# Group norm, two attention stages, layer norms and gated experts over batches

A Trainium2 kernel in raw Bass, and a series of changes to it. Each change is traced through the code, then its result is given.

A Python class `Steps` lists the work of four sections, `first`, `head`, `body` and `last`; `body` runs in a loop over the remaining batches and carries the expert steps of the batch before. Every engine walks the same step list and emits its own part of each step. PE writes scores into the alternating PSUM banks of `ps_one` and `ps_two`, ScalarE turns them into `probs`, and PE accumulates values and row sums in the two banks of `ps_acc`, which ScalarE and VectorE read at each `norm`. Order between engines comes only from semaphores: `events` numbers the uses of each kind, and `Section.value` turns a number into the count to wait for.

## The inputs

The reference program's inputs, by name, type and shape:

~~~text
x: float32 [8, 256, 32, 32]
L0_conv_norm_w: float32 [256]
L0_conv_norm_b: float32 [256]
L0_conv_qkv_w: float32 [768, 256]
L0_conv_qkv_b: float32 [768]
L0_conv_proj_w: float32 [256, 256]
L0_conv_proj_b: float32 [256]
L1_attn_W_K: float32 [256, 256]
L1_attn_b_K: float32 [256]
L1_attn_W_Q: float32 [256, 256]
L1_attn_b_Q: float32 [256]
L1_attn_W_V: float32 [256, 256]
L1_attn_b_V: float32 [256]
L1_attn_W_O: float32 [256, 256]
L1_attn_b_O: float32 [256]
L1_ffn_expert_sel: float32 [32, 256]
L1_ffn_keys: float32 [32, 256, 64]
L1_ffn_values: float32 [32, 64, 256]
~~~

## The kernel

This version passes the check below. Parts that the changes do not touch are left out, as marked.

~~~python
from contextlib import ExitStack
import numpy as np
import concourse.bass as bass
from concourse import mybir
ACT = mybir.ActivationFunctionType
ALU = mybir.AluOpType
AX_X = mybir.AxisListType.X
F32 = mybir.dt.float32
F32R = mybir.dt.float32r
BF16 = mybir.dt.bfloat16
P = 128
HALF = 512
HEADS_PER_GROUP = 4
MASKED = -1.0e30
def spread(main, side):
    out, done = [], 0
    for n, step in enumerate(main):
        out.append(step)
        upto = len(side) * (n + 1) // len(main)
        out += side[done:upto]
        done = upto
    return out
def rows_later(steps, by=2):
    out, held = [], []
    for s in steps:
        if s[0] == "row":
            held.append([s, by])
            continue
        out.append(s)
        for h in held:
            h[1] -= 1
        out += [h[0] for h in held if h[1] == 0]
        held = [h for h in held if h[1] > 0]
    return out + [h[0] for h in held]
class Steps:
    def __init__(self, tiles, halves, channel_tiles, expert_tiles):
        self.tiles, self.halves, self.groups, self.experts = tiles, halves, channel_tiles, expert_tiles
    def qk(self, st, g, halves=None):
        out = []
        for hf in range(self.halves) if halves is None else halves:
            out += [("qk", st, g, "q", hf), ("qk", st, g, "k", hf), ("stack", st, g, hf)]
        return out
    def v(self, st):
        return [("v", st, n) for n in range(self.tiles // 2)]
    def top(self, st, g, hf):
        per_half = self.tiles // self.halves
        out = []
        for j in range(HEADS_PER_GROUP):
            out += [("top", st, g, j, i) for i in range(per_half * hf, per_half * (hf + 1))] + [("row", st, g, j, hf)]
        return out
    def mix(self, st, g, hf, wide):
        last = self.tiles // self.halves * (hf + 1) if st else self.tiles
        return [("mix", st, g, hf, k, wide) for k in range(last)]
    def out(self, st, hf):
        return [("out", st, hf, ct) for ct in range(self.groups)]
    def first(self):
        return [("stats",), ("gn",), ("split", 0), ("split", 1)] + self.qk(0, 0) + self.v(0)[:2]
    def experts_of(self, tops):
        ups = [("up", hf, j) for hf in range(self.halves) for j in range(self.experts)]
        steps = spread(ups, tops) if tops else ups
        at = steps.index(("up", 0, self.experts - 1)) + 1
        behind = at + 2 if tops else at
        return steps[:at] + [("lower", 0)] + steps[at:behind] + [("down", 0)] + steps[behind:] + [("lower", 1)]
    def batch(self, experts):
        tops = rows_later(self.top(0, 0, 0) + self.top(0, 0, 1) + self.top(0, 1, 0) + self.top(0, 1, 1))
        if experts:
            steps = self.qk(0, 1, [0]) + [("logits",)] + self.v(0)[2:] + self.qk(0, 1, [1]) + [("inputs",)]
            steps += tops[:3] + [("turn",)] + tops[3:10] + self.experts_of(tops[10:])
        else:
            steps = self.v(0)[2:] + self.qk(0, 1) + tops
        a, b, c, d = (self.mix(0, g, hf, True) for hf in (0, 1) for g in (0, 1))
        steps += a[:1] + ([("down", 1)] if experts else []) + a[1:] + b[:1] + [("norm", 0, 0, 0), b[1], ("div", 0, 0, 0), b[2], ("fin", 0, 0, 0)] + b[3:]
        steps += c[:1] + [("norm", 0, 1, 0), c[1], ("div", 0, 1, 0), c[2], ("fin", 0, 1, 0), c[3]] + self.out(0, 0)
        steps += [c[4], ("lna", 0, 0), c[5], ("lnb", 0, 0), c[6], c[7], ("parts", 0)]
        steps += d[:1] + [("norm", 0, 0, 1), d[1]] + self.qk(1, 0, [0]) + [("div", 0, 0, 1), d[2], ("fin", 0, 0, 1)]
        t = rows_later(self.top(1, 0, 0))
        steps += d[3:5] + spread(d[5:8] + self.v(1)[:2], t)
        e, f, g, h = (self.mix(1, g, hf, hf == g) for hf in (0, 1) for g in (0, 1))
        t = rows_later(self.top(1, 1, 0))
        steps += e[:1] + [("norm", 0, 1, 1)] + self.qk(1, 1, [0]) + [("div", 0, 1, 1), e[1], e[2], ("fin", 0, 1, 1)]
        steps += [e[3]] + t[:3] + self.out(0, 1) + t[3:8] + [("lna", 0, 1)] + t[8:]
        steps += f[:1] + [("norm", 1, 0, 0), ("lnb", 0, 1), f[1], f[2], ("parts", 1), ("div", 1, 0, 0)]
        steps += self.qk(1, 0, [1]) + [("fin", 1, 0, 0)] + self.v(1)[2:]
        steps += spread([f[3]] + self.qk(1, 1, [1]), rows_later(self.top(1, 0, 1)))
        m = [g[1], ("div", 1, 1, 0), g[2], ("fin", 1, 1, 0)] + g[3:]
        t = rows_later(self.top(1, 1, 1))
        steps += g[:1] + [("norm", 1, 1, 0)] + spread(m[:-1], t[:-1]) + [m[-1], t[-1]]
        steps += h[:1] + [("norm", 1, 0, 1), h[1], ("div", 1, 0, 1), h[2], ("fin", 1, 0, 1), ("stats",), h[3]]
        steps += self.out(1, 0) + [("gn",), h[4], ("lna", 1, 0), h[5], ("split", 0), ("lnb", 1, 0), h[6], h[7]]
        steps += [("norm", 1, 1, 1), ("div", 1, 1, 1)] + self.qk(0, 0, [0]) + [("fin", 1, 1, 1)] + self.v(0)[:2]
        steps += self.out(1, 1)
        steps += [("split", 1), ("lna", 1, 1)] + self.qk(0, 0, [1]) + [("lnb", 1, 1)]
        return steps
    def last(self):
        return [("logits",), ("inputs",), ("turn",)] + self.experts_of([]) + [("down", 1)]
LINKS = {"stats": 3, "gn": 8, "div": 2, "lna": 1, "lnb": 5, "logits": 5}
N_CONSTS = 15
def events(steps):
    kinds = {}
    def add(kind, key):
        kinds.setdefault(kind, {})[key] = len(kinds.get(kind, {})) + 1
    turn = {"one": 0, "two": 0}
    def use(bank, key):
        add(f"{bank}{turn[bank] % 2}", key)
        turn[bank] += 1
    for s in steps:
        kind = s[0]
        add(kind, s)
        if kind in ("gn", "qk", "v", "out", "lna", "lnb", "logits", "turn", "up"):
            use("one", s)
        if kind == "mix":
            for n in range(2 if s[5] else HEADS_PER_GROUP):
                use("two" if s[5] else "one", s + (n,))
        if kind in ("top", "row"):
            use("two", s)
        if kind in ("norm", "down"):
            add("acc", s)
        if kind in ("split", "parts", "inputs"):
            add("acts", s)
        if kind == "stack":
            add(f"stacks{s[2]}{s[3]}", s[:3])
        for n in range(LINKS.get(kind, 0)):
            add("link", s + (n,))
    return kinds
def kernel_body(nc: bass.Bass, x, mats, vecs, norm_wb, sel_t, experts, out, w_dram):
    B, C, T = x.shape
    E = sel_t.shape[2]
    H = experts.shape[0] * P // E
    CT = C // P
    NH = T // HALF
    TT = T // P
    PH = HALF // P
    G = HEADS_PER_GROUP
    HD = P // G
    MID = 3 * HD
    ET = E * H // P
    EPT = P // H
    RING = 4
    SCALE = float(HD) ** -0.5
    NORM_GROUP = C // 32
    STACK = 16 * 3
    assert NH == 2 and ET * NH % RING == 0 and 4 * C == T
    plan = Steps(TT, NH, CT, ET)
    SECTIONS = {"first": plan.first(), "head": plan.batch(False), "body": plan.batch(True), "last": plan.last()}
    EVENTS = {name: events(steps) for name, steps in SECTIONS.items()}
    BEFORE = {"first": [], "head": ["first"], "body": ["first", "head"], "last": ["first", "head"]}
    class Section:
        def __init__(self, name, it=None):
            self.name, self.it = name, it
            self.steps, self.no = SECTIONS[name], EVENTS[name]
        def total(self, name, kind):
            return len(EVENTS[name].get(kind, {}))
        def value(self, kind, n, each=1):
            n += sum(self.total(b, kind) for b in BEFORE[self.name])
            if self.name == "body":
                return ((self.it - 1) * self.total("body", kind) + n) * each
            if self.name == "last":
                return ((B - 1) * self.total("body", kind) + n) * each
            return n * each
        def any(self, kind, n):
            value = n + sum(self.total(b, kind) for b in BEFORE[self.name])
            return value + ((B - 1) * self.total("body", kind) if self.name == "last" else 0) > 0
        def bank(self, u):
            return next((b, self.no[b][u]) for b in ("one0", "one1", "two0", "two1") if u in self.no.get(b, {}))
    def cols(st, i):
        return P * (i + 1) if st else T
    def first(st, hf, k):
        return max(0, P * (k - PH * hf)) if st else 0
    def last_tile(st, hf):
        return (PH * (hf + 1) if st else TT) - 1
    def last_mix(sec, s):
        _, st, g, hf = s
        return next(m for m in sec.no["mix"] if m[1:5] == (st, g, hf, last_tile(st, hf)))
    def half(hf):
        return slice(HALF * hf, HALF * hf + HALF)
    with ExitStack() as ctx:
        def sb(name, shape, dt=F32):
            return ctx.enter_context(nc.sbuf_tensor(name, shape, dt))
        def sem(name):
            return ctx.enter_context(nc.semaphore(name))
        w_hi = sb("w_hi", [P, 8, CT, C], F32R)
        w_lo = sb("w_lo", [P, 8, CT, C], F32R)
# ... lines 183 to 191 left out
        block_w = sb("block_w", [P, P])
        ones32 = sb("ones32", [P, HD])
        x_in = sb("x_in", [P, CT, T])
        x_res = sb("x_res", [P, CT, T])
# ... lines 196 to 206 left out
        rsum = sb("rsum", [P, HALF])
        o_sb = sb("o_sb", [P, HALF])
        var_sb = sb("var_sb", [P, HALF])
        rstd = sb("rstd", [P, HALF])
        st6 = sb("st6", [P, CT, NH, 6])
        mv = sb("mv", [P, CT, 2])
        small = sb("small", [P, 8, CT, 2])
        expert_sb = sb("expert_sb", [P, RING, CT * P + C])
        pad_sel = sb("pad_sel", [P, TT, E + 8])
        top8 = sb("top8", [P, TT, 8])
        w_turn = sb("w_turn", [P, NH, P])
        rtmp = squares[:, 0, :]
        w_tok = squares[:, 0, 0:TT * E].rearrange("p (i e) -> p i e", e=E)
        rest = squares[:, 1, 0:TT * (E + 8)].rearrange("p (i e) -> p i e", e=E + 8)
        gated = probs[:, 0, :, :]
        keys_parts = nat[:, 0, :].rearrange("p (r c) -> p r c", r=4)
        vals_parts = nat[:, 1, :].rearrange("p (r c) -> p r c", r=4)
        gated_hi = nat[:, 2, :].rearrange("p (r t) -> p r t", r=2)
        gated_lo = nat[:, 3, :].rearrange("p (r t) -> p r t", r=2)
        gate_bc = probs[:, 1, :, :]
        ps_two = ctx.enter_context(nc.psum_tensor("ps_two", [P, 2, T], F32))
        ps_one = ctx.enter_context(nc.psum_tensor("ps_one", [P, 2, HALF], F32))
        ps_acc = ctx.enter_context(nc.psum_tensor("ps_acc", [P, 2, HALF], F32))
        passed = sem("passed")
        passed_too = sem("passed_too")
        consts = sem("consts")
        fills = sem("fills")
        weights_in = sem("weights_in")
        weights_hi = sem("weights_hi")
        weights_lo = sem("weights_lo")
# ... lines 237 to 248 left out
        ln_root = sem("ln_root")
        xn_ready = sem("xn_ready")
        acts_hi = sem("acts_hi")
        acts_lo = sem("acts_lo")
        nat_hi_ready = sem("nat_hi_ready")
        stacked = [[[sem(f"stacked{g}_{hf}_{j}") for j in range(G)] for hf in range(NH)] for g in range(CT)]
        v_ready = sem("v_ready")
        row_ready = sem("row_ready")
        mixed = sem("mixed")
        acc_read = sem("acc_read")
        out_read = sem("out_read")
        att_ready = sem("att_ready")
        att_hi = sem("att_hi")
        att_lo = sem("att_lo")
        squared = sem("squared")
        gates = sem("gates")
        gates_out = sem("gates_out")
        gate_in = [sem(f"gate_in{n}") for n in range(RING)]
        expert_in = [sem(f"expert_in{n}") for n in range(RING)]
# ... lines 268 to 275 left out
        def f(ap):
            return ap.bitcast(F32)
        def run(eng, emit):
            emit(Section("first"), None)
            emit(Section("head"), 0)
            with eng.Fori(1, B) as it:
                emit(Section("body", it), it)
            emit(Section("last"), B)
        block = ctx.enter_context(nc.Block())
        @block.sync
        def _(sp):
# ... lines 287 to 292 left out
            def emit(sec, it):
                def hold(semaphore, kind, n, each=1):
                    sp.wait_ge(semaphore, sec.value(kind, n, each))
                    sp.sem_inc(passed, 1)
                def read(u):
                    b, n = sec.bank(u)
                    hold(bank_read[b], b, n)
# ... lines 300 to 332 left out
            last = Section("last")
            sp.wait_ge(gates_out, last.value("turn", 1, 16 * TT))
            for hf in range(NH):
                sp.wait_ge(stored[hf], last.value("turn", 1, 16))
        @block.gpsimd
        def _(pool):
# ... lines 339 to 344 left out
            pool.memset(mean_w[:], 1.0 / C).then_inc(consts, 1)
            pool.memset(ones32[:], 1.0).then_inc(consts, 1)
            pool.wait_ge(consts, 8)
            for m, value in ((ident, 1.0), (ident_bf, 1.0), (minus_bf, -1.0)):
# ... lines 349 to 362 left out
            def emit(sec, it):
                def hold(semaphore, kind, n, each=1):
                    pool.wait_ge(semaphore, sec.value(kind, n, each))
                    pool.sem_inc(passed_too, 1)
                def load_expert(m):
                    pool.dma_start(expert_sb[:, m % RING, :], experts[m % ET]).then_inc(expert_in[m % RING], 16)
                def load_gates(m):
                    hf, j = divmod(m, ET)
                    row = w_dram[EPT * j:EPT * j + EPT, half(hf)]
                    pool.dma_start(gate_bc[:, m % RING, :],
                                   bass.AP(row.tensor, row.offset, [[T, EPT], [0, H], [1, HALF]])
                                   ).then_inc(gate_in[m % RING], 16)
                def lower(m, upper_parts, parts, c, lowered):
                    pool.wait_ge(upper_parts, sec.value("up", m + 1))
                    pool.tensor_tensor(parts[:, 2 + m % 2, :], expert_sb[:, m % RING, c:c + C],
                                       f(parts[:, m % 2, :]), ALU.subtract).then_inc(lowered, 1)
# ... lines 379 to 407 left out
        def _(pe):
            def split(acc, lhs, rhs, start, stop):
                (lh, ll), (rh, rl) = lhs, rhs
                pe.matmul(acc, lh, rh, start=start, stop=False)
                pe.matmul(acc, lh, rl, start=False, stop=False)
                return pe.matmul(acc, ll, rh, start=False, stop=stop)
            def parts(m, k, lo, hi):
                return w_hi[:, m, k, lo:hi], w_lo[:, m, k, lo:hi]
            def expert(both, m, n):
                return both[:, m % 2, P * n:P * n + P], both[:, 2 + m % 2, P * n:P * n + P]
            def acts(k, lo, hi):
                return act_hi[:, k, lo:hi], act_lo[:, k, lo:hi]
            def emit(sec, it):
                def bank(u):
                    b, n = sec.bank(u)
                    if sec.any(b, n - 1):
                        pe.wait_ge(bank_read[b], sec.value(b, n - 1))
                    return (ps_one if b[:3] == "one" else ps_two)[:, int(b[3]), :]
                def filled(mm, u):
                    mm.then_inc(bank_full[sec.bank(u)[0]], 1)
                def read(u):
                    b, n = sec.bank(u)
                    pe.wait_ge(bank_read[b], sec.value(b, n))
                def maxima(s):
                    _, st, g, j, hf = s
                    u = ("top", st, g, j, PH * hf + PH - 1)
                    others = [("top", st, g, j, i) for i in range(PH * hf, PH * hf + PH - 1)]
                    others = [o for o in others if sec.bank(o)[0] != sec.bank(u)[0]]
                    return others[-1:] + [u]
                def times_values(s):
                    _, st, g, hf, k, wide = s
                    a = first(st, hf, k)
                    n = 2 if wide else G
                    read(s + (n - 2,))
                    read(s + (n - 1,))
                    if k == 0:
                        if g == 0:
                            pe.wait_ge(v_ready, sec.value("v", sec.no["v"][("v", st, (last_tile(st, hf) - 1) // 2)]))
                        if sec.any("acc", sec.no["acc"][("norm", st, g, hf)] - 1):
                            pe.wait_ge(acc_read, sec.value("acc", sec.no["acc"][("norm", st, g, hf)] - 1))
                        if sec.any("norm", sec.no["norm"][("norm", st, g, hf)] - 1):
                            pe.wait_ge(out_read, sec.value("norm", sec.no["norm"][("norm", st, g, hf)] - 1))
                    for j in range(G):
                        c = P * g + HD * j
                        pe.matmul(ps_acc[HD * j:HD * j + HD, 0, a:HALF], v_sb[:, k, c:c + HD],
                                  probs[:, sec.no["mix"][s] % 2, j, a:HALF],
                                  start=(k == 0), stop=(k == last_tile(st, hf)))
                def sums(s):
                    _, st, g, hf, k, _ = s
                    a = first(st, hf, k)
                    for j in range(G):
                        mm = pe.matmul(ps_acc[HD * j:HD * j + HD, 1, a:HALF], ones32[:],
                                       probs[:, sec.no["mix"][s] % 2, j, a:HALF],
                                       start=(k == 0), stop=(k == last_tile(st, hf)))
                    mm.then_inc(mixed, 1)
                def times_down(hf, j):
                    m = hf * ET + j
                    pe.wait_ge(gated_down, sec.value("up", m + 1))
                    pe.wait_ge(vals_down, sec.value("up", m + 1))
                    if j == 0:
                        pe.wait_ge(acc_read, sec.value("acc", sec.no["acc"][("down", hf)] - 1))
                    for ct in range(CT):
                        mm = split(ps_acc[:, ct, :], expert(vals_parts, m, ct), (gated_hi[:, m % 2, :], gated_lo[:, m % 2, :]),
                                   j == 0, j == ET - 1)
                    mm.then_inc(downed, 1)
                for s in sec.steps:
                    kind = s[0]
                    if kind == "gn":
                        pe.wait_ge(gn_stats, sec.value("gn", sec.no["gn"][s]))
                        filled(pe.matmul(bank(s)[:, 0:2 * CT], block_w[:],
                                         small[:, 0, :, :].rearrange("p k s -> p (k s)"),
                                         start=True, stop=True), s)
                    elif kind == "qk":
                        _, st, g, w, hf = s
# ... lines 482 to 499 left out
                    elif kind == "top":
# ... lines 501 to 507 left out
                        for c0 in range(0, n_keys, HALF):
# ... lines 509 to 512 left out
                            if diag:
                                mm = pe.matmul(acc[:, c1 - P:c1], ident_bf[:], mask_qk[:], start=False, stop=True)
                        filled(mm, s)
                    elif kind == "row":
                        _, st, g, j, hf = s
                        for u in maxima(s):
                            if sec.bank(u)[0] != sec.bank(s)[0]:
                                read(u)
                        acc = bank(s)
                        for i in range(PH * hf, PH * hf + PH):
                            mm = pe.matmul(acc[MID:MID + 1, P * i:P * i + P], tops[:, j, i:i + 1], minus_bf[:],
                                           start=True, stop=True)
                        filled(mm, s)
                    elif kind == "mix":
                        _, st, g, hf, k, wide = s
                        if k == 0:
                            pe.wait_ge(row_ready, sec.value("row", sec.no["row"][("row", st, g, G - 1, hf)]))
                        a = first(st, hf, k)
                        diag = st == 1 and k >= PH * hf
                        per = 2 if wide else 1
                        for n in range(G // per):
                            if n == G // per // 2 and k > 0:
                                times_values(("mix", st, g, hf, k - 1, wide))
                            u = s + (n,)
                            acc = bank(u)
                            for j in range(per * n, per * n + per):
                                at = acc[:, HALF * (j % per):HALF * (j % per) + HALF]
                                mm = pe.matmul(at[:, a:HALF], k_st[0:MID + 1, g, j, P * k:P * k + P],
                                               q_st[0:MID + 1, g, j, HALF * hf + a:HALF * hf + HALF],
                                               start=True, stop=not diag)
                                if diag:
                                    mm = pe.matmul(at[:, a:a + P], ident_bf[:], mask_kq[:], start=False, stop=True)
                            filled(mm, u)
                        if k > 0:
                            sums(("mix", st, g, hf, k - 1, wide))
                    elif kind == "norm":
                        _, st, g, hf = s
                        times_values(last_mix(sec, s))
                        sums(last_mix(sec, s))
                    elif kind == "out":
                        _, st, hf, ct = s
                        pe.wait_ge(att_lo, sec.value("fin", sec.no["fin"][("fin", st, CT - 1, hf)]))
                        acc = bank(s)
                        for k in range(CT):
                            mm = split(acc, parts(4 * st + 3, k, P * ct, P * ct + P),
                                       acts(k, HALF * hf, HALF * hf + HALF), k == 0, k == CT - 1)
                        filled(mm, s)
                    elif kind == "lna":
                        _, ln, hf = s
                        for ct in range(CT):
                            read(("out", ln, hf, ct))
                        acc = bank(s)
                        for k in range(CT):
                            mm = pe.matmul(acc, mean_w[:], x_res[:, k, half(hf)], start=(k == 0), stop=(k == CT - 1))
                        filled(mm, s)
                    elif kind == "lnb":
# ... lines 569 to 610 left out
        def _(act):
# ... lines 612 to 616 left out
            def emit(sec, it):
                def full(u):
                    b, n = sec.bank(u)
                    act.wait_ge(bank_full[b], sec.value(b, n))
                    return (ps_one if b[:3] == "one" else ps_two)[:, int(b[3]), :]
                def read(u):
                    b, n = sec.bank(u)
                    act.wait_ge(bank_read[b], sec.value(b, n))
                def done(ins, u):
                    ins.then_inc(bank_read[sec.bank(u)[0]], 1)
                def logarithms():
                    return sec.value("gn", gn_seen) + sec.value("lnb", lnb_seen) + sec.value("div", div_seen)
                def inverse_root(out_, var, ready):
                    act.activation(out_, var, ACT.Ln).then_inc(logged, 1)
                    act.wait_ge(logged, logarithms())
                    act.activation(out_, out_, ACT.Exp, scale=-0.5).then_inc(ready, 1)
                def upper_keys(m):
                    r = m % RING
                    act.wait_ge(expert_in[r], (sec.value("turn", 0) * (NH * ET // RING) + m // RING + 1) * 16)
                    act.copy(keys_parts[:, m % 2, :], expert_sb[:, r, 0:C]).then_inc(keys_up, 1)
                gn_seen = lnb_seen = div_seen = 0
                for s in sec.steps:
                    kind = s[0]
                    if kind == "gn":
                        gn_seen += 1
                        act.wait_ge(gn_var, sec.value("gn", gn_seen))
                        inverse_root(small[:, 5, :, 0], small[:, 4, :, 0], gn_root)
                    elif kind == "split":
                        hf = s[1]
                        act.wait_ge(xt_ready, sec.value("split", sec.no["split"][s]))
                        if sec.name != "first":
                            read(("out", 1, hf, CT - 1))
                        act.copy(act_hi[:, :, half(hf)], xt[:, :, :]).then_inc(acts_hi, 1)
                    elif kind == "qk":
                        _, st, g, w, hf = s
                        acc = full(s)
                        if w == "q":
                            other = 1 - g
                            n = {(0, 0): 2, (0, 1): 0, (1, 0): 1, (1, 1): 1}[(st, g)] if sec.name != "first" else 0
                            for j in range(G):
                                if sec.any(f"stacks{other}{hf}", n):
                                    act.wait_ge(stacked[other][hf][j], sec.value(f"stacks{other}{hf}", n, STACK))
                        m = 4 * st + "qk".index(w)
                        act.activation(nat[:, 2 * "qk".index(w), half(hf)], acc, ACT.Identity,
                                       bias=bias[:, m, g:g + 1]).then_inc(nat_hi_ready, 1)
                    elif kind == "v":
                        _, st, n = s
                        done(act.copy(v_sb[:, 2 * n:2 * n + 2, :].rearrange("p i c -> p (i c)"), full(s)), s)
                        b, number = sec.bank(s)
                        act.wait_ge(bank_read[b], sec.value(b, number))
# ... lines 667 to 672 left out
                                      ps_two[MID:MID + 1, int(b[3]), half(hf)]), s)
                        act.wait_ge(bank_read[b], sec.value(b, n))
                        act.sem_inc(row_ready, 1)
                    elif kind == "mix":
                        _, st, g, hf, k, wide = s
                        a = first(st, hf, k)
                        n = sec.no["mix"][s]
                        if sec.any("mix", n - 2):
                            act.wait_ge(mixed, sec.value("mix", n - 2))
                        if n <= 2 and sec.name == "body":
                            act.wait_ge(acc_read, sec.value("acc", sec.no["acc"][("down", NH - 1)]))
                        per = 2 if wide else 1
                        for i in range(G // per):
                            acc = full(s + (i,)).rearrange("p (g t) -> p g t", g=per)
                            done(act.activation(probs[:, n % 2, per * i:per * i + per, a:HALF], acc[:, :, a:HALF],
                                                ACT.Exp, scale=SCALE), s + (i,))
                    elif kind == "norm":
                        _, st, g, hf = s
                        act.wait_ge(mixed, sec.value("mix", sec.no["mix"][last_mix(sec, s)]))
                        if sec.any("norm", sec.no["norm"][s] - 1):
                            act.wait_ge(att_ready, sec.value("div", sec.no["norm"][s] - 1))
                        act.copy(o_sb[:], ps_acc[:, 0, :]).then_inc(out_read, 1)
                    elif kind == "div":
                        _, st, g, hf = s
                        if sec.any("lnb", lnb_seen):
                            act.wait_ge(xn_ready, sec.value("lnb", lnb_seen))
                        div_seen += 1
                        act.wait_ge(acc_read, sec.value("acc", sec.no["acc"][("norm",) + s[1:]]))
                        act.activation(rstd[:], rsum[:], ACT.Ln).then_inc(logged, 1)
                        act.wait_ge(logged, logarithms())
                        act.activation(rstd[:], rstd[:], ACT.Exp, scale=-1.0).then_inc(inverse, 1)
                    elif kind == "fin":
                        _, st, g, hf = s
                        act.wait_ge(att_ready, sec.value("div", sec.no["norm"][("norm",) + s[1:]]))
                        act.activation(act_hi[:, g, half(hf)], rsum[:], ACT.Identity,
                                       bias=bias[:, 4 * st + 2, g:g + 1]).then_inc(att_hi, 1)
# ... lines 709 to 715 left out
                    elif kind == "lnb":
# ... lines 717 to 719 left out
                        if sec.any("lnb", lnb_seen - 1):
                            act.wait_ge(xn_ready, sec.value("lnb", lnb_seen - 1))
                        act.wait_ge(att_ready, sec.value("div", div_seen))
                        inverse_root(rstd[:], var_sb[:], ln_root)
                    elif kind == "parts":
# ... lines 725 to 739 left out
                    elif kind == "up":
# ... lines 741 to 747 left out
                        act.copy(gated_hi[:, m % 2, :], gated[:, m % RING, :]).then_inc(gated_up, 1)
                        act.copy(vals_parts[:, m % 2, :], expert_sb[:, m % RING, C:2 * C]).then_inc(vals_up, 1)
                    elif kind == "logits":
                        done(act.activation(w_tok, full(s)[:, 0:TT * E].rearrange("p (i e) -> p i e", e=E),
# ... lines 752 to 754 left out
        def _(dve):
# ... lines 756 to 766 left out
            def emit(sec, it):
                def full(u):
                    b, n = sec.bank(u)
                    dve.wait_ge(bank_full[b], sec.value(b, n))
                    return (ps_one if b[:3] == "one" else ps_two)[:, int(b[3]), :]
                def read(u):
                    b, n = sec.bank(u)
                    dve.wait_ge(bank_read[b], sec.value(b, n))
                def done(ins, u):
                    ins.then_inc(bank_read[sec.bank(u)[0]], 1)
                def lower(m):
                    dve.wait_ge(gated_up, sec.value("up", m + 1))
                    dve.tensor_tensor(gated_lo[:, m % 2, :], gated[:, m % RING, :], f(gated_hi[:, m % 2, :]), ALU.subtract).then_inc(gated_down, 1)
                links = [0]
                def link(ins):
                    links[0] += 1
                    ins.then_inc(linked, 1)
                    dve.wait_ge(linked, sec.value("link", links[0]))
                def refine(y, var, tmp):
                    link(dve.tensor_tensor(tmp, var, y, ALU.mult))
                    link(dve.tensor_tensor(tmp, tmp, y, ALU.mult))
                    link(dve.tensor_scalar(tmp, tmp, -0.5, 1.5, ALU.mult, ALU.add))
                    link(dve.tensor_tensor(y, y, tmp, ALU.mult))
                for s in sec.steps:
                    kind = s[0]
                    if kind == "stats":
# ... lines 793 to 803 left out
                        dve.tensor_tensor(small[:, 0, :, 1], small[:, 1, :, 0], mv[:, :, 1],
                                          ALU.add).then_inc(gn_stats, 1)
                    elif kind == "gn":
                        n = sec.no["gn"][s]
# ... lines 808 to 813 left out
                        dve.tensor_scalar(small[:, 4, :, 0], small[:, 3, :, 1], 1e-5, None,
                                          ALU.add).then_inc(gn_var, 1)
                        dve.wait_ge(gn_root, sec.value("gn", n))
                        refine(small[:, 5, :, 0], small[:, 4, :, 0], small[:, 5, :, 1])
# ... lines 818 to 838 left out
                    elif kind == "qk":
# ... lines 840 to 843 left out
                        done(dve.scalar_tensor_tensor(out=nat[:, n + 1, half(hf)], in0=acc, scalar=bias[:, m, g:g + 1],
                                                      in1=f(nat[:, n, half(hf)]), op0=ALU.add,
                                                      op1=ALU.subtract), s)
                    elif kind == "top":
                        _, st, g, j, i = s
                        acc = full(s)
                        if i % PH == 0:
                            if sec.any("row", sec.no["row"][("row", st, g, j, i // PH)] - G):
                                dve.wait_ge(row_ready, sec.value("row", sec.no["row"][("row", st, g, j, i // PH)] - G))
                        done(dve.reduce_max(tops[:, j, i:i + 1], acc[:, 0:cols(st, i)], AX_X), s)
                    elif kind == "norm":
                        _, st, g, hf = s
                        dve.wait_ge(mixed, sec.value("mix", sec.no["mix"][last_mix(sec, s)]))
                        if sec.any("fin", sec.no["norm"][s] - 1):
                            dve.wait_ge(att_lo, sec.value("fin", sec.no["norm"][s] - 1))
                        dve.tensor_copy(rsum[:], ps_acc[:, 1, :]).then_inc(acc_read, 1)
                    elif kind == "div":
                        _, st, g, hf = s
                        dve.wait_ge(inverse, sec.value("div", sec.no["div"][s]))
                        link(dve.tensor_tensor(rsum[:], rsum[:], rstd[:], ALU.mult))
                        link(dve.scalar_tensor_tensor(out=rsum[:], in0=rsum[:], scalar=-2.0, in1=rstd[:],
                                                      op0=ALU.add, op1=ALU.mult))
                        dve.wait_ge(out_read, sec.value("div", sec.no["div"][s]))
                        dve.scalar_tensor_tensor(out=rsum[:], in0=o_sb[:], scalar=-1.0, in1=rsum[:],
                                                 op0=ALU.mult, op1=ALU.mult).then_inc(att_ready, 1)
                    elif kind == "fin":
                        _, st, g, hf = s
                        n = sec.no["fin"][s]
                        dve.wait_ge(att_ready, sec.value("div", n))
                        dve.wait_ge(att_hi, sec.value("fin", n))
                        dve.scalar_tensor_tensor(out=act_lo[:, g, half(hf)], in0=rsum[:],
                                                 scalar=bias[:, 4 * st + 2, g:g + 1],
                                                 in1=f(act_hi[:, g, half(hf)]),
                                                 op0=ALU.add, op1=ALU.subtract).then_inc(att_lo, 1)
                    elif kind == "out":
                        _, st, hf, ct = s
# ... lines 880 to 942 left out
                    elif kind == "down":
# ... lines 944 to 946 left out
                        dve.tensor_tensor(x_res[:, 1, half(hf)], ps_acc[:, 1, :], x_res[:, 1, half(hf)],
                                          ALU.add).then_inc(acc_read, 1)
                assert links[0] == len(sec.no.get("link", {})), (sec.name, links[0])
            run(dve, emit)
def next_batch(it, batches):
    return it + 1 if isinstance(it, int) else (it + 1) % batches
def kernel(**inputs):
# ... lines 954 to 957 left out
    T = Hh * Ww
    CT = C // P
# ... lines 960 to 968 left out
    E, _, H = keys.shape
    ET = E * H // P
    def by_partition(m):
        return np.moveaxis(m.reshape(m.shape[:-1] + (CT, P)), -1, 0)
# ... lines 973 to 984 left out
    args = [nc.dram_tensor(n, v.shape, mybir.dt.from_np(v.dtype), kind="ExternalInput").ap()
            for n, v in arrays.items()]
    out = nc.dram_tensor("out_dram", (B, C, T), F32, kind="ExternalOutput").ap()
    w_dram = nc.dram_tensor("gates_dram", (E, T), F32, kind="Internal").ap()
# ... lines 989 to 992 left out
~~~

## The check

Each version is built for the chip and then run in the instruction-level simulator with its race detector on. The run must end, and the outputs must be finite and agree with the reference within bounds. A version can fail by a data race (a PSUM bank conflict among them), a semaphore race, a deadlock, NaN or inf, wrong values, a read of memory that it has not written, or a refusal by the build. The simulator fills memory that was never written with NaN and refuses most reads of bytes that still belong to an earlier tile.

## Change 1, to the kernel above

~~~diff
--- before.py
+++ after.py
@@ -69,7 +69,7 @@
         else:
             steps = self.v(0)[2:] + self.qk(0, 1) + tops
         a, b, c, d = (self.mix(0, g, hf, True) for hf in (0, 1) for g in (0, 1))
-        steps += a[:1] + ([("down", 1)] if experts else []) + a[1:] + b[:1] + [("norm", 0, 0, 0), b[1], ("div", 0, 0, 0), b[2], ("fin", 0, 0, 0)] + b[3:]
+        steps += ([("down", 1)] if experts else []) + a + b[:1] + [("norm", 0, 0, 0), b[1], ("div", 0, 0, 0), b[2], ("fin", 0, 0, 0)] + b[3:]
         steps += c[:1] + [("norm", 0, 1, 0), c[1], ("div", 0, 1, 0), c[2], ("fin", 0, 1, 0), c[3]] + self.out(0, 0)
         steps += [c[4], ("lna", 0, 0), c[5], ("lnb", 0, 0), c[6], c[7], ("parts", 0)]
         steps += d[:1] + [("norm", 0, 0, 1), d[1]] + self.qk(1, 0, [0]) + [("div", 0, 0, 1), d[2], ("fin", 0, 0, 1)]
~~~

The change moves the `("down", 1)` step in `batch` from after the first `mix` step of `a` to before it. Two things are to be checked: whether every wait of `("down", 1)` is met by work that each engine issues before the first `mix`, and whether the `acc_read` wait on `n <= 2` still keeps the `probs` writes behind all uses of `gated` and `gate_bc`.

In `body`, `experts_of(tops[10:])` places every `up` step and `("lower", 1)` ahead of the changed line. `times_down` waits for `gated_down` and `vals_down` at `sec.value("up", m + 1)`, which counts `up` steps, and for `acc_read` at one less than its own number. Under `acc`, `("down", 0)` is 1, `("down", 1)` is 2 and the eight norms are 3 to 10, in either order. `down` takes no bank in `events`, so no bank number moves. The first `mix` gives PE scores and ScalarE exponentials; `times_down` awaits neither count. Its waits are met without that step.

The first two `mix` steps write `probs` slots 1 and 0, which are `gate_bc` and `gated`. ScalarE still waits there for `acc_read` at number 2. VectorE raises it in the same `down` step, with the same expert steps in front; only the first `mix` has left that stretch, and it uses neither view before this wait. The writes stay behind the experts. `head` has no `down`, and there `a` comes out in the same order.

Verdict: it passes the check.

Result: the version passed the check.

## Change 2, to the kernel above

This one passes the check and is taken as given; some later changes start from it.

~~~diff
--- before.py
+++ after.py
@@ -95,6 +95,8 @@
         return [("logits",), ("inputs",), ("turn",)] + self.experts_of([]) + [("down", 1)]
 LINKS = {"stats": 3, "gn": 8, "div": 2, "lna": 1, "lnb": 5, "logits": 5}
 N_CONSTS = 15
+def added_up(s):
+    return s[1] == 0 and s[4] < 7
 def events(steps):
     kinds = {}
     def add(kind, key):
@@ -224,6 +226,7 @@
         gated_hi = nat[:, 2, :].rearrange("p (r t) -> p r t", r=2)
         gated_lo = nat[:, 3, :].rearrange("p (r t) -> p r t", r=2)
         gate_bc = probs[:, 1, :, :]
+        psums = expert_sb[:, :, :]
         ps_two = ctx.enter_context(nc.psum_tensor("ps_two", [P, 2, T], F32))
         ps_one = ctx.enter_context(nc.psum_tensor("ps_one", [P, 2, HALF], F32))
         ps_acc = ctx.enter_context(nc.psum_tensor("ps_acc", [P, 2, HALF], F32))
@@ -635,6 +638,7 @@
                     act.wait_ge(expert_in[r], (sec.value("turn", 0) * (NH * ET // RING) + m // RING + 1) * 16)
                     act.copy(keys_parts[:, m % 2, :], expert_sb[:, r, 0:C]).then_inc(keys_up, 1)
                 gn_seen = lnb_seen = div_seen = 0
+                adds_seen = []
                 for s in sec.steps:
                     kind = s[0]
                     if kind == "gn":
~~~

## Change 3, on top of change 2

~~~diff
--- before.py
+++ after.py
@@ -117,6 +117,8 @@
             use("two", s)
         if kind in ("norm", "down"):
             add("acc", s)
+        if kind == "mix" and added_up(s):
+            add("add", s)
         if kind in ("split", "parts", "inputs"):
             add("acts", s)
         if kind == "stack":
@@ -170,9 +172,11 @@
         return max(0, P * (k - PH * hf)) if st else 0
     def last_tile(st, hf):
         return (PH * (hf + 1) if st else TT) - 1
+    def mix_at(sec, st, g, hf, k):
+        return next(m for m in sec.no["mix"] if m[1:5] == (st, g, hf, k))
     def last_mix(sec, s):
         _, st, g, hf = s
-        return next(m for m in sec.no["mix"] if m[1:5] == (st, g, hf, last_tile(st, hf)))
+        return mix_at(sec, st, g, hf, last_tile(st, hf))
     def half(hf):
         return slice(HALF * hf, HALF * hf + HALF)
     with ExitStack() as ctx:
@@ -258,6 +262,7 @@
         v_ready = sem("v_ready")
         row_ready = sem("row_ready")
         mixed = sem("mixed")
+        added = sem("added")
         acc_read = sem("acc_read")
         out_read = sem("out_read")
         att_ready = sem("att_ready")
@@ -452,16 +457,24 @@
                             pe.wait_ge(out_read, sec.value("norm", sec.no["norm"][("norm", st, g, hf)] - 1))
                     for j in range(G):
                         c = P * g + HD * j
-                        pe.matmul(ps_acc[HD * j:HD * j + HD, 0, a:HALF], v_sb[:, k, c:c + HD],
-                                  probs[:, sec.no["mix"][s] % 2, j, a:HALF],
-                                  start=(k == 0), stop=(k == last_tile(st, hf)))
+                        mm = pe.matmul(ps_acc[HD * j:HD * j + HD, 0, a:HALF], v_sb[:, k, c:c + HD],
+                                       probs[:, sec.no["mix"][s] % 2, j, a:HALF],
+                                       start=(k == 0), stop=(k == last_tile(st, hf)))
+                    if added_up(s):
+                        mm.then_inc(mixed, 1)
                 def sums(s):
                     _, st, g, hf, k, _ = s
                     a = first(st, hf, k)
+                    last = k == last_tile(st, hf)
                     for j in range(G):
                         mm = pe.matmul(ps_acc[HD * j:HD * j + HD, 1, a:HALF], ones32[:],
                                        probs[:, sec.no["mix"][s] % 2, j, a:HALF],
-                                       start=(k == 0), stop=(k == last_tile(st, hf)))
+                                       start=(k == 0 or st == 0), stop=last and st == 1)
+                    if st == 0:
+                        pe.wait_ge(added, sec.value("add", sec.no["add"][mix_at(sec, st, g, hf, k - 1)]))
+                        for j in range(G):
+                            mm = pe.matmul(ps_acc[HD * j:HD * j + HD, 1, :], ones32[:], psums[:, j, :],
+                                           start=False, stop=True)
                     mm.then_inc(mixed, 1)
                 def times_down(hf, j):
                     m = hf * ET + j
@@ -546,7 +559,7 @@
                                 if diag:
                                     mm = pe.matmul(at[:, a:a + P], ident_bf[:], mask_kq[:], start=False, stop=True)
                             filled(mm, u)
-                        if k > 0:
+                        if k > 0 and not added_up(("mix", st, g, hf, k - 1, wide)):
                             sums(("mix", st, g, hf, k - 1, wide))
                     elif kind == "norm":
                         _, st, g, hf = s
@@ -638,7 +651,6 @@
                     act.wait_ge(expert_in[r], (sec.value("turn", 0) * (NH * ET // RING) + m // RING + 1) * 16)
                     act.copy(keys_parts[:, m % 2, :], expert_sb[:, r, 0:C]).then_inc(keys_up, 1)
                 gn_seen = lnb_seen = div_seen = 0
-                adds_seen = []
                 for s in sec.steps:
                     kind = s[0]
                     if kind == "gn":
@@ -683,6 +695,8 @@
                         n = sec.no["mix"][s]
                         if sec.any("mix", n - 2):
                             act.wait_ge(mixed, sec.value("mix", n - 2))
+                        if st == 0 and sec.any("add", sec.no["add"].get(s, sec.no["add"][mix_at(sec, 0, g, hf, 6)] + 1) - 2):
+                            act.wait_ge(added, sec.value("add", sec.no["add"].get(s, sec.no["add"][mix_at(sec, 0, g, hf, 6)] + 1) - 2))
                         if n <= 2 and sec.name == "body":
                             act.wait_ge(acc_read, sec.value("acc", sec.no["acc"][("down", NH - 1)]))
                         per = 2 if wide else 1
@@ -855,6 +869,18 @@
                             if sec.any("row", sec.no["row"][("row", st, g, j, i // PH)] - G):
                                 dve.wait_ge(row_ready, sec.value("row", sec.no["row"][("row", st, g, j, i // PH)] - G))
                         done(dve.reduce_max(tops[:, j, i:i + 1], acc[:, 0:cols(st, i)], AX_X), s)
+                    elif kind == "mix" and added_up(s):
+                        _, st, g, hf, k, wide = s
+                        n = sec.no["add"][s]
+                        for u in range(2 if wide else G):
+                            read(s + (u,))
+                        if k == 0:
+                            if sec.any("mix", sec.no["mix"][s] - 1):
+                                dve.wait_ge(mixed, sec.value("mix", sec.no["mix"][s] - 1))
+                            dve.tensor_copy(psums, probs[:, sec.no["mix"][s] % 2, :, :]).then_inc(added, 1)
+                        else:
+                            dve.wait_ge(added, sec.value("add", n - 1))
+                            dve.tensor_tensor(psums, psums, probs[:, sec.no["mix"][s] % 2, :, :], ALU.add).then_inc(added, 1)
                     elif kind == "norm":
                         _, st, g, hf = s
                         dve.wait_ge(mixed, sec.value("mix", sec.no["mix"][last_mix(sec, s)]))
~~~

The change has VectorE add `probs` tiles into `psums` for `st == 0`, so that `sums` runs once per group and half there. Two things are to be checked: whether the `added` wait in ScalarE's `mix` covers the add of the `mix` two earlier, and whether VectorE's first add in `body` can finish before `("down", 1)`, given ScalarE's `acc_read` wait.

With 8 tiles, group `a` in `head` holds `mix` numbers 1 to 8, and `added_up` gives the first seven `add` numbers 1 to 7. Tile 7 has none, so `b[0]` is `mix` 9 but `add` 8. It writes `probs` slot 9 % 2 = 1, which `mix` 7 filled and add 7 reads. ScalarE's new wait asks for 8 - 2 = 6. `mixed` at 7 says only that PE's `times_values` has read the slot. PE waits for add 7 in `sums` for tile 7, inside the `norm` step that follows `b[0]`, so the full count of `b[0]`'s bank brings no order with that add either. ScalarE's first exponential of `b[0]` overwrites `probs` while VectorE's seventh add may still read it.

In `body`, `a[:1]` stands before `("down", 1)`. VectorE's copy for `a[0]` waits for bank reads that ScalarE raises; ScalarE, at `n` = 1, waits for `acc_read` of `("down", 1)`, which VectorE raises only after that copy. That circle is a second fault. `head` has no expert steps and runs before the loop, so the race is met first.

Verdict: it fails with a data race.

Result: the version failed with a data race.

~~~text
RaceCondition: Single-core race (core 0)
WRITE(probs) without proper synchronization with prior op READ(probs) which is DVE instruction #108, but this WRITE is only synchronized with DVE instructions through #107.
Prior Instruction I-9771 : DVE TensorTensor wait:S[added]>=6 out=[dt.float32@expert_sb_set:[[2048, 128], [1, 2048]]] in=[dt.float32@expert_sb_set:[[2048, 128], [1, 2048]], dt.float32@probs_set+2048:[[4096, 128], [1, 2048]]] op=AluOpType.add  update:S[added]++1
Current Instruction I-7042 : ACT Activation wait:S[two0_full]>=49 out=[dt.float32@probs_set+2048:[[4096, 128], [1, 1024]]] in=[dt.float32@ps_two_set:[[2048, 128], [1, 1024]], 0, 0.1767766952966369, 0] func=ActivationFunctionType.Exp  update:S[two0_read]++1
~~~

## Change 4, on top of change 2

This one passes the check and is taken as given; a later change starts from it.

~~~diff
--- before.py
+++ after.py
@@ -69,7 +69,7 @@
         else:
             steps = self.v(0)[2:] + self.qk(0, 1) + tops
         a, b, c, d = (self.mix(0, g, hf, True) for hf in (0, 1) for g in (0, 1))
-        steps += a[:1] + ([("down", 1)] if experts else []) + a[1:] + b[:1] + [("norm", 0, 0, 0), b[1], ("div", 0, 0, 0), b[2], ("fin", 0, 0, 0)] + b[3:]
+        steps += ([("down", 1)] if experts else []) + a + b[:1] + [("norm", 0, 0, 0), b[1], ("div", 0, 0, 0), b[2], ("fin", 0, 0, 0)] + b[3:]
         steps += c[:1] + [("norm", 0, 1, 0), c[1], ("div", 0, 1, 0), c[2], ("fin", 0, 1, 0), c[3]] + self.out(0, 0)
         steps += [c[4], ("lna", 0, 0), c[5], ("lnb", 0, 0), c[6], c[7], ("parts", 0)]
         steps += d[:1] + [("norm", 0, 0, 1), d[1]] + self.qk(1, 0, [0]) + [("div", 0, 0, 1), d[2], ("fin", 0, 0, 1)]
@@ -117,6 +117,8 @@
             use("two", s)
         if kind in ("norm", "down"):
             add("acc", s)
+        if kind == "mix" and added_up(s):
+            add("add", s)
         if kind in ("split", "parts", "inputs"):
             add("acts", s)
         if kind == "stack":
@@ -170,9 +172,11 @@
         return max(0, P * (k - PH * hf)) if st else 0
     def last_tile(st, hf):
         return (PH * (hf + 1) if st else TT) - 1
+    def mix_at(sec, st, g, hf, k):
+        return next(m for m in sec.no["mix"] if m[1:5] == (st, g, hf, k))
     def last_mix(sec, s):
         _, st, g, hf = s
-        return next(m for m in sec.no["mix"] if m[1:5] == (st, g, hf, last_tile(st, hf)))
+        return mix_at(sec, st, g, hf, last_tile(st, hf))
     def half(hf):
         return slice(HALF * hf, HALF * hf + HALF)
     with ExitStack() as ctx:
@@ -258,6 +262,7 @@
         v_ready = sem("v_ready")
         row_ready = sem("row_ready")
         mixed = sem("mixed")
+        added = sem("added")
         acc_read = sem("acc_read")
         out_read = sem("out_read")
         att_ready = sem("att_ready")
@@ -452,16 +457,24 @@
                             pe.wait_ge(out_read, sec.value("norm", sec.no["norm"][("norm", st, g, hf)] - 1))
                     for j in range(G):
                         c = P * g + HD * j
-                        pe.matmul(ps_acc[HD * j:HD * j + HD, 0, a:HALF], v_sb[:, k, c:c + HD],
-                                  probs[:, sec.no["mix"][s] % 2, j, a:HALF],
-                                  start=(k == 0), stop=(k == last_tile(st, hf)))
+                        mm = pe.matmul(ps_acc[HD * j:HD * j + HD, 0, a:HALF], v_sb[:, k, c:c + HD],
+                                       probs[:, sec.no["mix"][s] % 2, j, a:HALF],
+                                       start=(k == 0), stop=(k == last_tile(st, hf)))
+                    if added_up(s):
+                        mm.then_inc(mixed, 1)
                 def sums(s):
                     _, st, g, hf, k, _ = s
                     a = first(st, hf, k)
+                    last = k == last_tile(st, hf)
                     for j in range(G):
                         mm = pe.matmul(ps_acc[HD * j:HD * j + HD, 1, a:HALF], ones32[:],
                                        probs[:, sec.no["mix"][s] % 2, j, a:HALF],
-                                       start=(k == 0), stop=(k == last_tile(st, hf)))
+                                       start=(k == 0 or st == 0), stop=last and st == 1)
+                    if st == 0:
+                        pe.wait_ge(added, sec.value("add", sec.no["add"][mix_at(sec, st, g, hf, k - 1)]))
+                        for j in range(G):
+                            mm = pe.matmul(ps_acc[HD * j:HD * j + HD, 1, :], ones32[:], psums[:, j, :],
+                                           start=False, stop=True)
                     mm.then_inc(mixed, 1)
                 def times_down(hf, j):
                     m = hf * ET + j
@@ -546,7 +559,7 @@
                                 if diag:
                                     mm = pe.matmul(at[:, a:a + P], ident_bf[:], mask_kq[:], start=False, stop=True)
                             filled(mm, u)
-                        if k > 0:
+                        if k > 0 and not added_up(("mix", st, g, hf, k - 1, wide)):
                             sums(("mix", st, g, hf, k - 1, wide))
                     elif kind == "norm":
                         _, st, g, hf = s
@@ -683,6 +696,9 @@
                         n = sec.no["mix"][s]
                         if sec.any("mix", n - 2):
                             act.wait_ge(mixed, sec.value("mix", n - 2))
+                        if len(adds_seen) > 1 and sec.any("add", adds_seen[-2]):
+                            act.wait_ge(added, sec.value("add", adds_seen[-2]))
+                        adds_seen.append(sec.no["add"].get(s, adds_seen[-1] if adds_seen else 0))
                         if n <= 2 and sec.name == "body":
                             act.wait_ge(acc_read, sec.value("acc", sec.no["acc"][("down", NH - 1)]))
                         per = 2 if wide else 1
@@ -855,6 +871,18 @@
                             if sec.any("row", sec.no["row"][("row", st, g, j, i // PH)] - G):
                                 dve.wait_ge(row_ready, sec.value("row", sec.no["row"][("row", st, g, j, i // PH)] - G))
                         done(dve.reduce_max(tops[:, j, i:i + 1], acc[:, 0:cols(st, i)], AX_X), s)
+                    elif kind == "mix" and added_up(s):
+                        _, st, g, hf, k, wide = s
+                        n = sec.no["add"][s]
+                        for u in range(2 if wide else G):
+                            read(s + (u,))
+                        if k == 0:
+                            if sec.any("mix", sec.no["mix"][s] - 1):
+                                dve.wait_ge(mixed, sec.value("mix", sec.no["mix"][s] - 1))
+                            dve.tensor_copy(psums, probs[:, sec.no["mix"][s] % 2, :, :]).then_inc(added, 1)
+                        else:
+                            dve.wait_ge(added, sec.value("add", n - 1))
+                            dve.tensor_tensor(psums, psums, probs[:, sec.no["mix"][s] % 2, :, :], ALU.add).then_inc(added, 1)
                     elif kind == "norm":
                         _, st, g, hf = s
                         dve.wait_ge(mixed, sec.value("mix", sec.no["mix"][last_mix(sec, s)]))
~~~

## Change 5, on top of change 4

~~~diff
--- before.py
+++ after.py
@@ -469,12 +469,7 @@
                     for j in range(G):
                         mm = pe.matmul(ps_acc[HD * j:HD * j + HD, 1, a:HALF], ones32[:],
                                        probs[:, sec.no["mix"][s] % 2, j, a:HALF],
-                                       start=(k == 0 or st == 0), stop=last and st == 1)
-                    if st == 0:
-                        pe.wait_ge(added, sec.value("add", sec.no["add"][mix_at(sec, st, g, hf, k - 1)]))
-                        for j in range(G):
-                            mm = pe.matmul(ps_acc[HD * j:HD * j + HD, 1, :], ones32[:], psums[:, j, :],
-                                           start=False, stop=True)
+                                       start=(k == 0), stop=(k == last_tile(st, hf)))
                     mm.then_inc(mixed, 1)
                 def times_down(hf, j):
                     m = hf * ET + j
@@ -559,7 +554,7 @@
                                 if diag:
                                     mm = pe.matmul(at[:, a:a + P], ident_bf[:], mask_kq[:], start=False, stop=True)
                             filled(mm, u)
-                        if k > 0 and not added_up(("mix", st, g, hf, k - 1, wide)):
+                        if k > 0:
                             sums(("mix", st, g, hf, k - 1, wide))
                     elif kind == "norm":
                         _, st, g, hf = s
~~~

The change restores the ones matmuls on `probs` for every `mix` in `sums` and drops the matmuls on `psums`, while VectorE's adds stay. Two things are to be checked: whether `mixed` rises exactly once per `mix` across `times_values` and `sums`, and whether VectorE's adds into `psums` remain ordered against every other use of `expert_sb`.

`times_values` still ends with `if added_up(s):` and `mm.then_inc(mixed, 1)`, and `sums` raises `mixed` for every tile it serves. `sums` now runs for all tiles, so each of tiles 0 to 6 of a `st == 0` group counts twice. In `head`, group `a` brings `mixed` to 8 after tile 3 and to 14 before its `norm`, although only 8 is meant to say that all eight tiles are in.

PE issues the scores of `b[0]`, then, in `norm`, `times_values` for tile 7. ScalarE, having seen `b[0]`'s banks full, knows PE only up to those scores. Its `norm` wait for 8 has long passed, so it copies `ps_acc[:, 0, :]` while PE's first tile 7 matmul writes partitions 0 to 31 of that bank. The Trainium skill's PSUM page calls this a collision that the hardware does not arbitrate.

VectorE's lines are unchanged and PE drops its reads of `psums`. The copy at `b[0]` follows ScalarE's wait for add 7 through `read`, so the adds stay in order with one another; the fault is the `mixed` count.

Verdict: it fails with a data race.

Result: the version failed with a data race.

~~~text
PsumBankConflict: PSUM bank conflict (core 0): Activation READ(ps_acc) and the earlier PE WRITE(ps_acc) both use PSUM bank 6, partitions 0-31, and nothing orders them: the earlier instruction is PE instruction #382 and engine Activation is only synchronized with PE instructions through #381. Two engines may not access one 2048-byte PSUM bank within the same 32-partition quadrant at the same time, reads included and whether or not their bytes overlap (here partitions 0-31 on PE and 0-127 on Activation): the bank is one single-ported RAM per partition and the hardware does not arbitrate. On trn2 the NEFF runs to completion and NRT reports TRAINIUM_NC_ERROR_TYPE_PSUM_COLLISION (NRT_EXEC_COMPLETED_WITH_ERR, code 1004), a colliding read can return corrupted data and a colliding Activation or DVE write is mostly dropped; measured for every pairing of a PE write, an Activation read or write and a DVE read or write in one block, clean across quadrants and across banks. Order the two with a semaphore wait, or put them on different banks. (neuron-cc's scheduler fences such pairs, in a pass concourse does not run; Tile serializes the accesses to each PSUM bank.)
[cut]
~~~

## Change 6, to the kernel above

~~~diff
--- before.py
+++ after.py
@@ -531,7 +531,7 @@
                         diag = st == 1 and k >= PH * hf
                         per = 2 if wide else 1
                         for n in range(G // per):
-                            if n == G // per // 2 and k > 0:
+                            if n == 2 and k > 0:
                                 times_values(("mix", st, g, hf, k - 1, wide))
                             u = s + (n,)
                             acc = bank(u)
@@ -544,6 +544,8 @@
                                     mm = pe.matmul(at[:, a:a + P], ident_bf[:], mask_kq[:], start=False, stop=True)
                             filled(mm, u)
                         if k > 0:
+                            if wide:
+                                times_values(("mix", st, g, hf, k - 1, wide))
                             sums(("mix", st, g, hf, k - 1, wide))
                     elif kind == "norm":
                         _, st, g, hf = s
~~~

The change issues `times_values` for wide `mix` steps after all score matmuls of the step, just before `sums`, and keeps its place for narrow steps. Two things are to be checked: whether each earlier `mix` gets exactly one `times_values` call before its `mixed` increment, and whether the `bank_read` waits ahead of the second score bank can be met before that call.

For a narrow step `G // per` is 4, so the old test was `n == 2` already and nothing moves. For a wide step `n` takes 0 and 1: the test never holds, and the new `if wide:` makes the call once, under `k > 0`, directly before `sums`. An eight-tile group thus gets calls for tiles 0 to 6 at `k` = 1 to 7, and `norm` makes the one for tile 7. `sums` follows each call and alone raises `mixed`, so the count is one per `mix`, after both reads of its `probs` slot.

Take back-to-back wide steps and call the current one `mix` n. Its second score bank waits for the read of the second bank of `mix` n - 1. ScalarE does that read once PE has filled the bank, which the previous step did, and once `mixed` reaches n - 3; for the first two `mix` steps of `body` it also awaits `acc_read` of `("down", 1)`, a step that PE issues before the second `mix`. PE has by then issued `sums` for n - 2. Neither needs `times_values` for n - 1.

Where `top` or `row` uses lie between, VectorE and ScalarE read those banks without waiting on that call either. In the group's second step the call's `acc_read` and `out_read` waits look back to an earlier `norm` or `down`. No circle forms.

Verdict: it passes the check.

Result: the version passed the check.
